# A change to a kernel

A Trainium2 kernel in raw Bass. Each change is traced through the code before it is run; then its result is given, and at the end why.

## The inputs

The reference program's inputs, by name, type and shape:

~~~text
x: float32 [16, 64, 256]
ctx_2048: float32 [16, 64, 256]
pos_BxS2: int32 [16, 64]
itok_BxS_4096_4607: int32 [16, 64]
mask_1xSxS2_ff0: float32 [1, 64, 64]
g_xattn: float32 [4]
g_ffn: float32 [4]
L0_xattn_Wi: float32 [768, 16]
L0_xattn_bi: float32 [16]
L0_xattn_Wf: float32 [768, 16]
L0_xattn_bf: float32 [16]
L0_xattn_ln_scale: float32 [256]
L0_ffn_w_gate: float32 [1024, 256]
L0_ffn_w_up: float32 [1024, 256]
L0_ffn_w_down: float32 [256, 1024]
L1_xattn_Wq: float32 [64, 64]
L1_xattn_bq: float32 [64]
L1_xattn_Wk: float32 [64, 64]
L1_xattn_bk: float32 [64]
L1_xattn_Wv: float32 [64, 64]
L1_xattn_bv: float32 [64]
L1_xattn_Wo: float32 [64, 64]
L1_xattn_bo: float32 [64]
L1_ffn_router_w: float32 [256, 8]
L1_ffn_gate_w: float32 [8, 256, 512]
L1_ffn_up_w: float32 [8, 256, 512]
L1_ffn_down_w: float32 [8, 512, 256]
L2_xattn_Wq: float32 [256, 2048]
L2_xattn_bq: float32 [2048]
L2_xattn_Wk: float32 [256, 512]
L2_xattn_bk: float32 [512]
L2_xattn_Wv: float32 [256, 512]
L2_xattn_bv: float32 [512]
L2_xattn_Wo: float32 [2048, 256]
L2_xattn_qn_w: float32 [128]
L2_xattn_kn_w: float32 [128]
L2_ffn_gate_w: float32 [16, 256]
L2_ffn_expert_up_w: float32 [16, 352, 256]
L2_ffn_expert_down_w: float32 [16, 256, 176]
L2_ffn_shared_up_w: float32 [704, 256]
L2_ffn_shared_down_w: float32 [256, 352]
L3_xattn_Wq: float32 [2048, 256]
L3_xattn_Wk: float32 [512, 256]
L3_xattn_Wv: float32 [512, 256]
L3_xattn_Wo: float32 [256, 2048]
L3_xattn_q_norm_w: float32 [128]
L3_xattn_k_norm_w: float32 [128]
L3_ffn_w_gate_up: float32 [2048, 256]
L3_ffn_w_proj: float32 [256, 1024]
~~~

## The kernel

This version passes the check below. Parts that the changes do not touch are left out, as marked.

~~~python
from contextlib import ExitStack
import numpy as np
import concourse.bass as bass
from concourse import mybir
F32 = mybir.dt.float32
BF16 = mybir.dt.bfloat16
I32 = mybir.dt.int32
ALU = mybir.AluOpType
ACT = mybir.ActivationFunctionType
AX = mybir.AxisListType
P = 128
B, S, D = 16, 64, 256
N = B * S
NT = N // P
KC = D // P
HALF = N // 2
# ... lines 17 to 22 left out
        self.sem, self.n = sem, 0
# ... lines 24 to 29 left out
        self.nc, self.at, self.end = nc, start, end
    def __call__(self, name, shape, dt):
        size = int(np.prod(shape[1:])) * (2 if dt == BF16 else 4)
        self.at = (self.at + 63) // 64 * 64
# ... lines 34 to 37 left out
class Turn:
    def __init__(self, sem, start):
        self.sem, self.start = sem, start
    def at(self, n):
        return self.sem, self.start + n
# ... lines 43 to 47 left out
def program(nc, a):
    ctx = ExitStack()
    with ctx:
        def sb(name, shape, dt=F32):
            return ctx.enter_context(nc.sbuf_tensor(name, shape, dt))
        def sem(name):
            return ctx.enter_context(nc.semaphore(name))
        xt = sb("x_tok", [P, NT, D])
        yt = sb("y_tok", [P, NT, D])
        ct = sb("ctx_tok", [P, NT, D])
        YCh = sb("ctxT_yT_hi", [P, 2, KC, N], BF16)
        YCl = sb("ctxT_yT_lo", [P, 2, KC, N], BF16)
        cTh, yTh = YCh[:, 0, :, :], YCh[:, 1, :, :]
        cTl, yTl = YCl[:, 0, :, :], YCl[:, 1, :, :]
        identf = sb("ident_f32", [P, P])
        identb = sb("ident_bf16", [P, P], BF16)
        onesb = sb("ones_bf16", [P, 2], BF16)
        onesf = sb("ones_f32", [P, P])
        gates = sb("gates", [P, 8])
        st6 = sb("ln_stats", [P, NT, 6])
        mv = sb("ln_mean_var", [P, NT, 2])
        ve = sb("ln_var_eps", [P, NT])
        rstd = sb("ln_rstd", [P, NT])
        nw_i = sb("newton_int", [P, 256], I32)
        nw_a = sb("newton_a", [P, 256])
        nw_b = sb("newton_b", [P, 256])
        m1rw = sb("kept_m1_router", [P, KC, 8])
        m1tb = sb("kept_m1_tables", [P, 96])
# ... lines 76 to 81 stand in the diff
        psb = ps[:, :, :].bitcast(BF16)
        dve_step, act_step, pool_step = Chain(sem("dve_step")), Chain(sem("act_step")), Chain(sem("pool_step"))
        pe_end = sem("pe_end")
        stage_done = sem("stage_done")
        loaded = sem("loaded")
        ident_ready = sem("ident_ready")
        y_ready = sem("y_ready")
        yT_ps = sem("yT_in_psum")
        yTh_ready = sem("yT_hi_ready")
# ... lines 91 to 97 stand in the diff
                last.then_inc(pe_end, 1)
                n_pe_end[0] += 1
                eng.wait_ge(pe_end, n_pe_end[0])
            eng.sem_inc(stage_done, 1)
        def finish(eng, k, last=None):
            done(eng, last)
            eng.wait_ge(stage_done, 4 * k)
        def rsqrt(eng, seq, out, v, shape):
            n = int(np.prod(shape))
            def view(t):
                w = t[:, 0:n]
                return w.rearrange("p (a b) -> p a b", b=shape[-1]) if len(shape) == 2 else w
            i, s, t = view(nw_i), view(nw_a), view(nw_b)
            seq(eng, eng.tensor_scalar(i, v.bitcast(I32), 1, None, ALU.logical_shift_right))
            seq(eng, eng.tensor_scalar(out.bitcast(I32), i, -1.0, RSQRT_SEED, ALU.mult, ALU.add))
            for _ in range(3):
                seq(eng, eng.tensor_tensor(s, out, out, ALU.mult))
                seq(eng, eng.scalar_tensor_tensor(t, s, -0.5, v, ALU.mult, ALU.mult))
                seq(eng, eng.scalar_tensor_tensor(out, t, 1.5, out, ALU.add, ALU.mult))
        def rsqrt_wide(eng, seq, out, v, n):
            for c in range(0, n, 256):
# ... lines 119 to 128 stand in the diff
            dve_step(e, e.tensor_scalar(ve[:, own], mv[:, own, 1], LN_EPS, None, ALU.add))
            rsqrt(e, dve_step, rstd[:, own], ve[:, own], [last - first])
            for i in range(first, last):
                e.tensor_scalar(yt[:, i, :], xt[:, i, :], mv[:, i, 0:1], rstd[:, i:i + 1],
                                ALU.subtract, ALU.mult).then_inc(y_ready, 1)
        def ln_dve(e):
            ln_tiles(e, 0, NT)
        def turn_pe(e, turn, src, ln=0):
            for b in range(4):
                cc, th = b % 2, b // 2
                for j in range(4):
                    if ln:
                        e.wait_ge(y_ready, NT * (ln - 1) + 4 * th + j + 1)
                    ins = e.transpose(ps[:, b, j * P:(j + 1) * P], src[:, 4 * th + j, cc * P:(cc + 1) * P], identf[:, :])
                ins.then_inc(yT_ps, 1)
        def turn_pe_routed(e, src, ln, route):
            def turned(b, first, last):
                cc, th = b % 2, b // 2
                for j in range(first, last):
                    e.wait_ge(y_ready, NT * (ln - 1) + 4 * th + j + 1)
                    ins = e.transpose(ps[:, b, j * P:(j + 1) * P], src[:, 4 * th + j, cc * P:(cc + 1) * P], identf[:, :])
                return ins
            for b in range(2):
                turned(b, 0, 4).then_inc(yT_ps, 1)
            for b in (2, 3):
# ... lines 154 to 177 left out
        trig = early("sin_cos", [P, 2, 2, N], F32, END - 16 * 1024)
        trig_ang = early("angles", [P, 2, N], F32, ARENA + 48 * 1024)
        trig_trn = early("turns", [P, 2, N], F32, ARENA + 56 * 1024)
        trig_red = early("reduced", [P, 2, N], F32, ARENA + 64 * 1024)
        trig_pos = early("q_positions", [P, N], I32, ARENA + 72 * 1024)
        trig_kp = early("k_positions", [P, B], I32, ARENA + 76 * 1024)
        trig_kpf = early("k_positions_f32", [P, B], F32, ARENA + 76 * 1024 + 64)
        trig_row = early("frequencies", [P, S], F32, ARENA + 76 * 1024 + 128)
        trig_col = early("frequency_column", [P, 1], F32, ARENA + 77 * 1024)
        trig_q = early("quarter_turn", [P, 1], F32, ARENA + 77 * 1024 + 64)
        trig_in = sem("trig_loaded")
        trig_f = sem("trig_ready")
        def setup_sync(e):
            e.dma_start(trig_kp[:, :], a["a3_kpos"]).then_inc(trig_in, 16)
            e.dma_start(trig_row[:, :], a["a3_rows"][0:1, 0:S].broadcast_to([P, S])).then_inc(trig_in, 16)
            e.dma_start(trig_col[:, :], a["a3_freq"]).then_inc(trig_in, 16)
            e.dma_start(trig_pos[:, :], a["itok"].unsqueeze(0).broadcast_to([P, N])).then_inc(trig_in, 16)
            e.dma_start(identf[:, :], a["ident"]).then_inc(loaded, 16)
            e.dma_start(gates[:, 0:4], a["g_xattn"].unsqueeze(0).broadcast_to([P, 4])).then_inc(loaded, 16)
            e.dma_start(gates[:, 4:8], a["g_ffn"].unsqueeze(0).broadcast_to([P, 4])).then_inc(loaded, 16)
            e.dma_start(ct[:, :, :], a["ctx"].rearrange("(t p) d -> p t d", p=P)).then_inc(loaded, 16)
            e.dma_start(xt[:, :, :], a["x"].rearrange("(t p) d -> p t d", p=P)).then_inc(loaded, 16)
            e.dma_start(a["m1_rows"].rearrange("(t p) d -> p t d", p=P),
                        a["m1_zeros"].unsqueeze(1).broadcast_to([P, TILES, D])).then_inc(m1_zero, 16)
            e.dma_start(m1rw[:, :, :], a["m1_router"].rearrange("(c p) n -> p c n", p=P)).then_inc(routers_loaded, 16)
            e.dma_start(m1tb[:, :], a["m1_tables"]).then_inc(routers_loaded, 16)
# ... lines 204 to 209 stand in the diff
            turn_pe(e, 0, ct)
            e.sem_inc(stage_done, 1)
            e.wait_ge(yT_ps, 4)
            e.wait_ge(stage_done, 4)
        def setup_act(e):
            e.wait_ge(loaded, LOADED)
            turn_act(e, 0, cTh)
            act_step(e, e.activation(gates[:, :], gates[:, :], ACT.Tanh))
            e.wait_ge(yTh_ready, 4)
            e.wait_ge(trig_f, 1)
            e.activation(trig[:, :, 0, :], trig_red[:, :, :], ACT.Sin).then_inc(trig_f, 1)
            act_step(e, e.activation(trig_red[:, :, :], trig_red[:, :, :], ACT.Abs))
            act_step(e, e.activation(trig[:, :, 1, :], trig_red[:, :, :], ACT.Sin, bias=trig_q[:, 0:1], scale=-1.0))
            e.sem_inc(trig_f, 1)
            finish(e, 1)
        TWO_PI_HI = 6.28125
        TWO_PI_LO = float(2 * np.pi - 6.28125)
        PI = 3.1415925
        def setup_dve(e):
            e.wait_ge(trig_in, 64)
            e.memset(trig_q[:, :], float(np.pi / 2))
            dve_step(e, e.tensor_copy(trig_kpf[:, :], trig_kp[:, :]))
            dve_step(e, e.tensor_tensor(trig_ang[:, 0, :].rearrange("p (b t) -> p b t", b=B), bc(trig_kpf[:, :], 2, S), bc(trig_row[:, :], 1, B), ALU.mult))
            dve_step(e, e.tensor_copy(trig_ang[:, 1, :], trig_pos[:, :]))
# ... lines 234 to 257 left out
        L0_G, L0_T = 4, N // 4
# ... lines 259 to 278 left out
        LH = m("l0_lhs_parts", [96, N], BF16)
        PP = m("l0_rhs_parts", [96, N], BF16)
        RH = m("l0_rhs_blocks", [96, 16, N], BF16)
        va = m("l0_values_1", [P, NT, NH0, DH0 + 1], F32)
        Hs = m("l0_h", [P, NT, NH0, DH0 + 1], F32)
        Qh = m("l0_q_by_head_hi", [P, KC, 2, N], BF16)
        Ql = m("l0_q_by_head_lo", [P, KC, 2, N], BF16)
# ... lines 286 to 334 left out
        def l0_pe(e):
# ... lines 336 to 338 left out
            for bank, cols in ((4, slice(32, 64)), (5, slice(0, 32))):
# ... lines 340 to 365 left out
            def scores(i):
# ... lines 367 to 372 left out
                for hh in range(2):
                    for n, (kk, q) in enumerate(((cTh, Qh), (cTl, Qh), (cTh, Ql))):
                        for g in range(4):
                            r = slice(32 * g, 32 * g + 32)
                            for b2 in range(2):
                                t = slice(64 * (2 * i + b2), 64 * (2 * i + b2) + 64)
# ... lines 379 to 381 left out
            def heads_out(i):
# ... lines 383 to 387 left out
                for h in range(NH0):
                    g, at_ = h % 8 // 2, 64 * (2 * (h // 8) + h % 2)
                    for b2 in range(2):
                        r = slice(64 * b2, 64 * b2 + 64)
# ... lines 392 to 454 left out
        def l0_dve(e):
# ... lines 456 to 460 left out
            ln_dve(e)
# ... lines 462 to 481 left out
            def parts(g):
                own, t = slice(32 * g, 32 * g + 32), slice(g * L0_T, (g + 1) * L0_T)
                for src, dst, k1, k2 in ((MP_, PP, 2, 0), (AP_, LH, 0, 1)):
                    for part in range(3):
                        ins = e.tensor_scalar(dst[32 * part:32 * part + 32, t], src[own, part, :], l0k[own, k1:k1 + 1], l0k[own, k2:k2 + 1], ALU.mult, ALU.add)
# ... lines 487 to 505 left out
            def centred(u):
                two = slice(2 * u, 2 * u + 2)
# ... lines 508 to 527 left out
            def residual(u):
                two = slice(2 * u, 2 * u + 2)
# ... lines 530 to 538 left out
                x = xt[:, two, :].rearrange("p t (h d) -> p t h d", h=NH0)
# ... lines 540 to 583 left out
        f0xT = m("f0_xT_int", [P, KC, N], BF16)
# ... lines 585 to 593 left out
        f0hd = sb("f0_hadamard", [P, P])
        f0c = sb("f0_scalars", [P, 32])
        f0m = sb("f0_absmax", [P, 4 * NT])
# ... lines 597 to 611 left out
        f0_te = sem("f0_interT_ready")
        f0_zp = sem("f0_z_in_psum")
        f0_zs = sem("f0_z_scale_ready")
        f0_rd = sem("f0_z_rounded")
        f0_z = sem("f0_z_int_ready")
# ... lines 617 to 623 left out
        def f0_pe(e):
# ... lines 625 to 642 left out
            def inter_turned(i):
                e.wait_ge(f0_bf, i + 1)
                if i:
                    e.wait_ge(f0_te, i)
# ... lines 647 to 651 left out
            def hadamard(i):
                e.wait_ge(f0_te, i + 1)
                if i:
                    e.wait_ge(f0_rd, i)
                for j in range(FJ):
                    ins = e.matmul(ps[:, 4 + j // 4, (j % 4) * P:(j % 4 + 1) * P], f0T[:, i % 2, j, :], f0hd[:, :], start=True, stop=True)
                ins.then_inc(f0_zp, 1)
            def z_turned(i):
                e.wait_ge(f0_z, i + 1)
                e.wait_ge(f0_te, min(i + 2, NT))
# ... lines 662 to 687 left out
        def f0_act(e):
# ... lines 689 to 699 left out
            def interT(i):
                e.wait_ge(f0_tp, i + 1)
                if i >= 2:
                    e.wait_ge(f0_zp, i - 1)
                e.activation(f0T[:, i % 2, :, :].rearrange("p j t -> p (j t)"), ps[:, 6:8, :].rearrange("p a b -> p (a b)"), ACT.Copy).then_inc(f0_te, 1)
            def rounded(i):
                e.wait_ge(f0_zs, i + 1)
                if i >= 2:
                    e.wait_ge(f0_z, i - 1)
                e.activation(f0z32[:, i % 2, :], ps[:, 4:6, :].rearrange("p a b -> p (a b)"), ACT.Identity,
                             scale=f0m[:, 24 + i:25 + i], bias=f0c[:, 10:11]).then_inc(f0_rd, 1)
# ... lines 711 to 726 left out
        def f0_dve(e):
            ln_dve(e)
# ... lines 729 to 767 left out
            def z_scale(i):
                zm, zs = f0m[:, 16 + i:17 + i], f0m[:, 24 + i:25 + i]
                e.wait_ge(f0_zp, i + 1)
# ... lines 771 to 775 left out
            def z_int(i):
                e.wait_ge(f0_rd, i + 1)
                if i >= 2:
                    e.wait_ge(f0_ztp, i - 1)
                e.tensor_scalar(f0zq[:, i % 2, :], f0z32[:, i % 2, :], -ROUND, 127.0, ALU.add, ALU.min).then_inc(f0_z, 1)
            def residual(i):
                e.wait_ge(f0_o, i + 1)
                e.scalar_tensor_tensor(xt[:, i, :], ps[:, 0, 0:D], f0m[:, 16 + i:17 + i], xt[:, i, :], ALU.mult, ALU.add).then_inc(f0_ou, 1)
# ... lines 784 to 823 left out
        c1_in = Turn(loaded, LOADED)
# ... lines 825 to 883 left out
        def c1_pe(e):
# ... lines 885 to 919 left out
            def scores(n):
                u, r = n // 4, slice(32 * (n % 4), 32 * (n % 4) + 32)
# ... lines 922 to 927 left out
            def scoresT(n):
                u, r = n // 4, slice(32 * (n % 4), 32 * (n % 4) + 32)
# ... lines 930 to 1037 left out
        def c1_dve(e):
# ... lines 1039 to 1041 left out
            ln_dve(e)
# ... lines 1043 to 1074 left out
            def residual(i):
                e.wait_ge(c1_full, c1_events["wo", i])
                dve_step(e, e.scalar_tensor_tensor(xt[:, i, :], ps[:, 7, 0:T1], gates[:, 1:2], xt[:, i, :], ALU.mult, ALU.add))
                e.sem_inc(c1_read, 1)
                dve_step(e, e.tensor_scalar(xt[:, i, :], xt[:, i, :], c1b[:, 5:6], None, ALU.add))
# ... lines 1080 to 1131 left out
        def moe(tag, k, ln, turn, experts, chunks, group, rw, lvl, route, use, loads_before):
# ... lines 1133 to 1142 left out
            yTf = m(tag + "_yT", [P, KC, N], F32)
            cw = m(tag + "_combine", [P, NT, 32], F32)
            cwT = m(tag + "_combineT", [96, N], BF16)
            c1_, c2_ = m(tag + "_rest", [32, N], F32), m(tag + "_part", [32, N], BF16)
# ... lines 1147 to 1168 left out
            def sync(e, ahead):
                e.wait_ge(stage_done, 4 * (k - 1))
                e.dma_start(sl[:, :], a[tag + "_rows"]).then_inc(s_in, 16)
                def load(q, s, it):
                    if not isinstance(it, int) or it > 0:
                        e.wait_ge(s_wl, q - group + 1)
                    e.dma_start(wr[:, s:s + 1, :], a[tag + "_w"][bass.ds(q, 1), :, :].rearrange("q p n -> p q n")).then_inc(s_w[s], 16)
# ... lines 1176 to 1196 left out
            def pe(e):
# ... lines 1198 to 1204 left out
                e.wait_ge(routers_loaded, ROUTERS_LOADED)
# ... lines 1206 to 1213 left out
                def down(n, s, half, b, first):
                    e.wait_ge(s_hl, n + 1)
                    for j in range(4):
                        i = 4 * half + j
                        o = ps[:, i // 2, (i % 2) * D:(i % 2 + 1) * D]
                        t = slice(j * P, (j + 1) * P)
                        for x, (l, r) in enumerate(((hh, wh), (hl, wh), (hh, wl))):
                            ins = e.matmul(o, l[:, b, t], r[:, s, 2 * D:3 * D], start=(first and i % 2 == 0 and x == 0), stop=False,
                                           skip_group_check=True)
                    ins.then_inc(s_d, 1)
                def body(it):
                    for n_ in range(steps):
# ... lines 1226 to 1228 left out
                        tk = slice(half * HALF, (half + 1) * HALF)
# ... lines 1230 to 1250 left out
                        if not fresh or n_ >= shared:
                            e.matmul(ps[:, 6 + n_ % 2, :], sl[:, bass.ds(q * P, P)], cwT[:, tk], start=True, stop=True).then_inc(s_r, 1)
# ... lines 1253 to 1282 left out
            def dve(e):
                ln_tiles(e, NT - 1, NT)
                turn_dve(e, turn, yTh, yTl)
                e.wait_ge(routers_loaded, ROUTERS_LOADED)
# ... lines 1287 to 1320 left out
                for b in range(4):
                    dve_step(e, e.tensor_tensor(xt[:, 2 * b:2 * b + 2, :], xt[:, 2 * b:2 * b + 2, :],
# ... lines 1323 to 1390 left out
            dve_step(e, e.tensor_tensor(pr, pr, sel, ALU.mult))
            shared_h(4)
            dve_step(e, e.tensor_reduce(sm, pr, AX.X, ALU.add))
            dve_step(e, e.tensor_scalar(sm, sm, 1e-20, None, ALU.add))
            dve_step(e, e.reciprocal(sm, sm))
            dve_step(e, e.tensor_scalar(sm, sm, gates[:, 6:7], None, ALU.mult))
            dve_step(e, e.tensor_tensor(cw[:, :, 0:16], pr, sm.unsqueeze(2).broadcast_to(t16), ALU.mult))
            shared_h(5)
        SATURATED = float(24 * np.log(2))
        TILES = N // P + 8 - 1
        W1 = 3 * 1024
        m = Map(nc, ARENA, END - 8 * W1 * 4)
        m1yg = m("m1_rows_by_expert", [P, TILES, D], F32)
        over_yT = (m.at + 63) // 64 * 64
        m1yT = m("m1_yT", [P, KC, N], F32)
        m1og = nc.alloc_sbuf_tensor_at("m1_rows_back", [P, NT, D], F32, offset=over_yT)
        m1sg = m("m1_silu", [P, 2, 512], F32)
        m1h = m("m1_h", [P, 2, 512], F32)
        m1xT = m("m1_tileT", [P, 2, KC, P], F32)
        m1hT = m("m1_hT", [P, 2, 4, P], F32)
        m1l, m1eq = m("m1_logits", [P, 64], F32), m("m1_ties", [P, 64], F32)
        m1one = m("m1_one_hot", [P, 64], F32)
        m1in, m1at = m("m1_counts", [P, 64], F32), m("m1_slots", [P, 64], F32)
        m1mx, m1pr, m1mm = m("m1_max", [P, NT], F32), m("m1_prob", [P, NT], F32), m("m1_first", [P, NT], F32)
        m1tl, m1ct, m1bs = m("m1_tiles", [P, 8], F32), m("m1_tiles_sum", [P, 8], F32), m("m1_base", [P, 8], F32)
# ... lines 1416 to 1421 stand in the diff
        f3w = YCh[:, :, :, :].rearrange("p r k n -> p (r k n)").bitcast(F32)
        f3b, f3m = (YCl[:, r, :, :].rearrange("p k n -> p (k n)") for r in range(2))
        free = yt[:, :, :].rearrange("p t d -> p (t d)").bitcast(BF16)
        f3t = (nc.alloc_sbuf_tensor_at("f3_ternary_even", [P, 2048], BF16, offset=over_yT)[:, :], m("f3_ternary", [P, 2048], BF16)[:, :])
        f3o = free[:, 2048:4096]
        f3sc, f3sb, f3th = m("f3_scales", [P, 32], F32), m("f3_scales_bf16", [P, 32], BF16), m("f3_thresholds", [P, 32], F32)
        f3_in = sem("f3_loaded")
        f3_b = sem("f3_w_rounded")
        f3_q = sem("f3_w_ternary")
        f3_te = sem("f3_wT_ready")
        f3_st = sem("f3_wT_stored")
        m1_wl = sem("m1_w_loaded")
        m1_zero = sem("m1_rows_zeroed")
        m1_lg = Turn(l0_g, 2)
        m1_mx = Turn(l0_f, 1)
        m1_ex = Turn(l0_l, 1)
        m1_one = Turn(f0_x, 2)
        m1_cnt = Turn(f0_tot, 0)
        m1_slot = Turn(f0_sc, 1)
        m1_out = sem("m1_rows_scattered")
        m1_yl = [sem(f"m1_rows_loaded{i}") for i in range(3)]
        m1_xp = Turn(f0_xp, KC)
        m1_xt = Turn(f0_xT, KC)
        m1_gu = Turn(f0_gu, 2 * NT)
        m1_si = Turn(f0_si, NT)
        m1_h = Turn(f0_us, NT)
        m1_hp = Turn(f0_ztp, NT)
        m1_ht = Turn(f0_zt, NT)
# ... lines 1450 to 1456 stand in the diff
        def m1_weights(e):
            e.wait_ge(stage_done, 12)
            for x in range(1, 8):
                e.dma_start(m1w[:, x * W1:(x + 1) * W1], a["m1_w"][x, :, :]).then_inc(m1_wl, 16)
        def f3_load(e, r):
            src = a["f3_proj"] if r == 2 else a["f3_gate_up"][r * FI:(r + 1) * FI, :]
            e.dma_start(f3w.rearrange("p (t c) -> p t c", c=FI if r == 2 else D), src.rearrange("(t p) c -> p t c", p=P)).then_inc(f3_in, 16)
        def m1_sync(e, ahead):
            e.wait_ge(stage_done, 16)
            e.dma_start(m1w[:, 0:W1], a["m1_w"][0, :, :]).then_inc(m1_wl, 16)
            f3_load(e, 0)
            e.wait_ge(f3_b, 1)
            f3_load(e, 1)
            e.wait_ge(m1_out, 16 * NT)
# ... lines 1471 to 1476 stand in the diff
                    e.dma_start(a["f3_prepared"][:, 2048 * (t // 5):2048 * (t // 5 + 1)], f3o).then_inc(f3_st, 16)
# ... lines 1478 to 1486 stand in the diff
                for i in range(4 * half, 4 * half + 4):
                    for kc in range(KC):
                        ins = e.matmul(ps[:, 4, i * 8:(i + 1) * 8], m1yT[:, kc, i * P:(i + 1) * P], m1rw[:, kc, :],
                                       start=(kc == 0), stop=(kc == KC - 1))
                ins.then_inc(m1_lg.sem, 1)
            e.wait_ge(routers_loaded, ROUTERS_LOADED)
            turn_pe_routed(e, yt, 4, route)
            e.wait_ge(*m1_one.at(1))
            e.matmul(ps[:, 5, 0:64], onesf[:, :], m1one[:, :], start=True, stop=True)
            e.matmul(ps[:, 6, 0:64], m1up[:, :], m1one[:, :], start=True, stop=True).then_inc(m1_cnt.sem, 1)
            def tile_turned(t):
                e.wait_ge(m1_yl[t // 5], 16)
                if t:
                    e.wait_ge(*m1_xt.at(t))
                for kc in range(KC):
                    ins = e.transpose(ps[:, 0, kc * P:(kc + 1) * P], m1yg[:, t, kc * P:(kc + 1) * P], identf[:, :])
                q = f3_chunk(t)
                if q is not None:
                    e.wait_ge(f3_q, q // 4 + 1)
                    if q:
                        e.wait_ge(f3_te, q)
                    for k in range(4):
                        j = 4 * (q % 2) + k
                        at_ = j * D + (q // 2 % 2) * P if q < 8 else (k % 2) * FI + (2 * (q - 8) + k // 2) * P
                        ins = e.transpose(psb[:, 0, 512 + k * P:512 + (k + 1) * P], f3t[q // 4 % 2][:, at_:at_ + P], identb[:, :])
                ins.then_inc(m1_xp.sem, 1)
            def gate_up(t):
                own = e.value_load(m1ei[0:1, t:t + 1], min_val=0, max_val=7 * W1)
# ... lines 1515 to 1517 left out
                for kc in range(KC):
                    for r in range(2):
                        ins = e.matmul(ps[:, 1 + 2 * r + t % 2, :], m1xT[:, t % 2, kc, :], m1w[:, bass.ds(own + (2 * r + kc) * 512, 512)],
                                       start=(kc == 0), stop=(kc == KC - 1))
                ins.then_inc(m1_gu.sem, 1)
                return own
# ... lines 1524 to 1530 left out
            def down(t, own):
                e.wait_ge(*m1_ht.at(t + 1))
                if t >= 2:
                    e.wait_ge(m1_ot, t - 1)
                for c in range(4):
                    ins = e.matmul(ps[:, 6 + t % 2, 0:D], m1hT[:, t % 2, c, :], m1w[:, bass.ds(own + 2048 + c * D, D)],
# ... lines 1537 to 1542 left out
            for n in range(TILES + 2):
                if n < TILES:
                    owners[n] = gate_up(n)
                if n + 1 < TILES:
                    tile_turned(n + 1)
                if 1 <= n <= TILES:
# ... lines 1549 to 1554 left out
        def m1_act(e, context_act):
# ... lines 1556 to 1573 left out
            e.activation(m1pr[:, :], m1mx[:, :], ACT.Exp, scale=-1.0).then_inc(m1_ex.sem, 1)
# ... lines 1575 to 1581 left out
            for t in range(TILES):
# ... lines 1583 to 1590 left out
            hT(TILES - 1)
            e.wait_ge(*m1_ht.at(TILES))
# ... lines 1593 to 1596 left out
        def m1_dve(e):
# ... lines 1598 to 1604 left out
            e.wait_ge(routers_loaded, ROUTERS_LOADED)
# ... lines 1606 to 1624 left out
            dve_step(e, e.tensor_copy(m1pi[:, :], m1pf[:, :]))
            e.sem_inc(m1_slot.sem, 1)
            dve_step(e, e.tensor_tensor(m1cm[:, :, :], m1ct[:, :].unsqueeze(1).broadcast_to([P, TILES, 8]),
                                        m1tb[:, 72:72 + TILES].unsqueeze(2).broadcast_to([P, TILES, 8]), ALU.is_le))
            dve_step(e, e.tensor_reduce(m1ef[:, :], m1cm[:, :, :], AX.X, ALU.add))
            dve_step(e, e.tensor_scalar(m1ei[:, 0:TILES], m1ef[:, :], 7.0, float(W1), ALU.min, ALU.mult))
            e.sem_inc(m1_slot.sem, 1)
            e.wait_ge(*m1_ex.at(1))
            dve_step(e, e.tensor_scalar(m1pr[:, :], m1pr[:, :], 1.0, None, ALU.add))
            dve_step(e, e.reciprocal(m1pr[:, :], m1pr[:, :]))
            dve_step(e, e.tensor_scalar(m1pr[:, :], m1pr[:, :], gates[:, 5:6], None, ALU.mult))
# ... lines 1636 to 1657 left out
            def tile_copied(t):
                e.wait_ge(*m1_xp.at(t + 1))
                q = f3_chunk(t)
                if q is not None:
                    if q % 4 == 0 and q:
                        e.wait_ge(f3_st, 16 * (q // 4))
                    e.tensor_copy(f3o[:, 512 * (q % 4):512 * (q % 4 + 1)], psb[:, 0, 512:1024]).then_inc(f3_te, 1)
                if t >= 2:
                    e.wait_ge(*m1_gu.at(t - 1))
                e.tensor_copy(m1xT[:, t % 2, :, :], ps[:, 0, 0:D].rearrange("p (c t) -> p c t", c=KC)).then_inc(m1_xt.sem, 1)
            def out_copied(t):
                e.wait_ge(*m1_dn.at(t + 1))
                e.tensor_copy(m1yg[:, t, :], ps[:, 6 + t % 2, 0:D]).then_inc(m1_ot, 1)
            f3_steps(0, range(5))
            tile_copied(0)
            for t in range(TILES):
                if t + 1 < TILES:
                    tile_copied(t + 1)
                e.wait_ge(*m1_si.at(t + 1))
                if t >= 2:
                    e.wait_ge(*m1_hp.at(t - 1))
                e.tensor_tensor(m1h[:, t % 2, :], ps[:, 3 + t % 2, :], m1sg[:, t % 2, :], ALU.mult).then_inc(m1_h.sem, 1)
                if t >= 2:
                    out_copied(t - 2)
                if t in F3_AT:
# ... lines 1683 to 1694 stand in the diff
            e.wait_ge(*m1_slot.at(1))
# ... lines 1696 to 1704 stand in the diff
        A2_W = 2 * NT
        def a2_sem(name):
            return Turn(attention_sems[name], EARLY.get(name, 0))
        def a3_sem(name):
            return Turn(attention_sems[name], EARLY.get(name, 0) + A2_TOTALS[name])
        A2_AHEAD, A2_OUT = 7, 7
        A2_SLOTS = range(-A2_AHEAD, 4 * NT + A2_OUT + 1)
        m = Map(nc, ARENA, END - 56 * 1024)
        a2wo = m("a2_wo", [P, HQ, D], F32)
        a2kt = m("a2_kT", [P, 2, HK, P], F32)
        a2qT = m("a2_qT", [P, 2, QQ, 512], F32)
        a2qs = m("a2_q_squares", [P, QQ, 512], F32)
        a2kf = m("a2_k_biased", [P, 512], F32)
        a2ksq = m("a2_k_squares", [P, 512], F32)
        a2kn = m("a2_k", [P, 512], F32)
        a2sc = m("a2_probs", [P, 3, 512], F32)
        a2pt = m("a2_probsT", [P, 2, 512], F32)
        a2at = m("a2_outT", [P, 2, HQ, 2, S], F32)
        a2c = m("a2_columns", [P, 32], F32)
        a2row = m("a2_bias_row", [P, 512], F32)
        a2msk = m("a2_mask", [P, S], F32)
        a2half = m("a2_minus_half", [P, 16], F32)
        a2kss = m("a2_k_square_sums", [P, HK], F32)
        a2rk = m("a2_k_rstd", [P, HK], F32)
        a2qss = m("a2_q_square_sums", [P, 2, 16], F32)
# ... lines 1730 to 1739 left out
        a2_kvw = Turn(f0_in, 64)
# ... lines 1741 to 1758 left out
        def a2_ahead(e):
            e.wait_ge(*m1_dn.at(TILES))
# ... lines 1761 to 1794 left out
        def a2_context_act(e):
            a2_tokens_copied(e, 0)
            for x in range(NT + A2_EARLY_V):
                i, r = x % NT, x // NT
                own = a2v[:, i, :, :].rearrange("p j d -> p (j d)") if r else a2kw[:, i, :]
                e.wait_ge(*a2_kp.at(x + 1))
                e.activation(own, ps[:, x % 4, :], ACT.Copy).then_inc(a2_cr, 1)
        def a2_pe(e):
# ... lines 1803 to 1821 left out
            def heads_out(w):
# ... lines 1823 to 1828 left out
                for j in range(2):
                    for b2 in range(2):
                        r = slice(S * b2, S * b2 + S)
# ... lines 1832 to 1905 left out
        def a2_act(e):
# ... lines 1907 to 1918 left out
                e.wait_ge(*a2_kTp.at(i + 1))
                if i >= 2:
                    e.wait_ge(*a2_s.at(2 * i - 2))
                e.activation(a2kt[:, i % 2, :, :], ps[:, 5, :].rearrange("p (j t) -> p j t", j=HK), ACT.Copy, scale=a2c[:, 18:19]).then_inc(a2_kT.sem, 1)
            def exponentials(w):
                e.wait_ge(*a2_mx.at(w + 1))
                for c in range(8):
                    own = a2sc[:, w % 3, c * S:(c + 1) * S]
                    ins = e.activation(own, own, ACT.Exp, bias=a2mx[:, w % 3, c:c + 1], accum_out=a2sm[:, w % 3, c:c + 1])
                ins.then_inc(a2_ex.sem, 1)
            def key_squares(i):
                e.wait_ge(*a2_kr.at(i + 1))
                if i:
                    e.wait_ge(*a2_ks.at(i))
                e.activation(a2ksq[:, :], a2kf[:, :], ACT.Square, scale=float(1.0 / np.sqrt(np.float32(HD)))).then_inc(a2_k2.sem, 1)
            for n in A2_SLOTS:
                if a2_group(n, 1 - A2_AHEAD) is not None:
                    query_squares(n + A2_AHEAD - 1)
                if a2_pair(n, 2) is not None:
                    key_squares(a2_pair(n, 2))
                if a2_unit(n, 3) is not None:
                    probsT(a2_unit(n, 3))
                if a2_pair(n, 1) is not None:
                    keysT(a2_pair(n, 1))
                if a2_unit(n, 0) is not None:
# ... lines 1944 to 1950 stand in the diff
                e.wait_ge(*a2_sp.at(4 * i + 4))
                if i >= 2:
                    e.wait_ge(*a2_rq.at(i - 1))
                e.tensor_scalar(a2qss[:, i % 2, :], ps[:, 7, D:D + 16], HD * 1e-6, None, ALU.add).then_inc(a2_sr.sem, 1)
            def queries(g):
                i, j = g // 4, g % 4
                v4 = "p (b h t) -> p b h t"
                e.wait_ge(*a2_qp.at(g + 1))
                if i >= 2:
                    e.wait_ge(*a2_s.at(2 * (i - 2) + j // 2 + 1))
                bias = bc(a2c[:, 4 * j:4 * j + 4], 1, 2).unsqueeze(3).broadcast_to([P, 2, 4, S])
                e.tensor_tensor(a2qT[:, i % 2, j, :].rearrange(v4, b=2, h=4), ps[:, 6, :].rearrange(v4, b=2, h=4), bias, ALU.add).then_inc(a2_q.sem, 1)
            def maxima(w):
                full = [P, 8, S]
                v = a2sc[:, w % 3, :].rearrange("p (c t) -> p c t", c=8)
                e.wait_ge(*a2_s.at(w + 1))
                e.wait_ge(*a2_rq.at(w // 2 + 1))
                if w >= 3:
                    e.wait_ge(*a2_pTp.at(w - 2))
                rq = a2rq[:, w // 2 % 2, (w % 2) * 8:(w % 2) * 8 + 8]
                e.tensor_tensor(v, ps[:, 0, :].rearrange("p (c t) -> p c t", c=8), rq.unsqueeze(2).broadcast_to(full), ALU.mult).then_inc(a2_sd.sem, 1)
                e.wait_ge(*a2_sd.at(w + 1))
                dve_step(e, e.tensor_tensor(v, v, a2msk[:, :].unsqueeze(1).broadcast_to(full), ALU.add))
                dve_step(e, e.tensor_reduce(a2mx[:, w % 3, :], v, AX.X, ALU.max))
                e.tensor_scalar(a2mx[:, w % 3, :], a2mx[:, w % 3, :], -1.0, None, ALU.mult).then_inc(a2_mx.sem, 1)
# ... lines 1976 to 2012 left out
            def residual(i):
                e.wait_ge(*a2_wp.at(i + 1))
                e.scalar_tensor_tensor(xt[:, i, :], ps[:, 7, 0:D], gates[:, 2:3], xt[:, i, :], ALU.mult, ALU.add).then_inc(a2_res.sem, 1)
# ... lines 2016 to 2099 left out
        a3tr = a3_over("sin_cos", [P, 2, 2, N], F32, a3_over_ang)
# ... lines 2101 to 2301 left out
        def a3_dve(e):
            ln_dve(e)
# ... lines 2304 to 2375 left out
            def residual(i):
                e.wait_ge(*a3_wp.at(i + 1))
                e.scalar_tensor_tensor(xt[:, i, :], ps[:, 7, 0:D], gates[:, 3:4], xt[:, i, :], ALU.mult, ALU.add).then_inc(a3_res.sem, 1)
# ... lines 2379 to 2454 left out
        def f3_pe(e):
# ... lines 2456 to 2458 left out
            def down(n, c, half, b, first):
                e.wait_ge(f3_hl, n + 1)
                e.wait_ge(f3_sl, n + 1)
                for j in range(4):
                    i = 4 * half + j
                    t = slice(j * P, (j + 1) * P)
                    for x, l in enumerate((f3qh, f3ql)):
                        e.matmul(ps[:, 6, i:i + 1], l[:, b, t], onesb[:, 0:1], start=(first and i == 0 and x == 0), stop=False,
                                 skip_group_check=True)
                    for x, l in enumerate((f3hh, f3hl)):
                        ins = e.matmul(ps[:, i // 2, (i % 2) * D:(i % 2 + 1) * D], l[:, b, t], f3P[:, c, :],
                                       start=(first and i % 2 == 0 and x == 0), stop=False, skip_group_check=True)
                ins.then_inc(f3_d, 1)
            def body(it):
                fresh = isinstance(it, int)
                for n_ in range(F3_STEPS):
                    n, half = F3_STEPS * it + n_, n_ % 2
                    tk = slice(half * HALF, (half + 1) * HALF)
                    for r, bank, done, ahead, filled in ((0, (4, 7)[n_ % 2], f3_si, 1, f3_g), (1, 5, f3_h, 0, f3_u)):
                        if not fresh or n_ > ahead:
                            e.wait_ge(done, n - ahead)
                        for kc in range(KC):
                            w = f3T[:, r, kc, bass.ds((2 * it + n_ // 2) * P, P)]
# ... lines 2482 to 2484 left out
                    if not fresh or n_ > 1:
                        m_ = (n_ - 2) % F3_STEPS
                        c = 2 * it + n_ // 2 - 1
                        down(n - 2, c if fresh else bass.ds(c, 1), half, m_, fresh and n_ < 4)
# ... lines 2489 to 2511 left out
        def f3_dve(e):
# ... lines 2513 to 2538 left out
            for i in range(NT):
                ins = e.scalar_tensor_tensor(xt[:, i, :], ps[:, i // 2, (i % 2) * D:(i % 2 + 1) * D], f3r[:, i:i + 1], xt[:, i, :],
# ... lines 2541 to 2563 left out
        def _(e):
# ... lines 2565 to 2568 left out
            e.dma_start(a["out"].rearrange("(t p) d -> p t d", p=P), xt[:, :, :]).then_inc(x_stored, 16)
# ... lines 2570 to 2590 left out
def bf16_bits(v):
    return (np.ascontiguousarray(v, dtype=np.float32).view(np.uint32) >> 16).astype(np.uint16)
def constants():
    c = {}
    c["ident"] = np.eye(P, dtype=np.float32)
    start = (np.arange(N) % S == 0)
    c["l0_rows"] = np.stack([np.where(start, 0.0, 1.0), np.where(start, -3e38, 0.0)]).astype(np.float32)[:, :N // 4]
    p = np.arange(P)
    c["l0_head_masks"] = (p[:, None] // 16 % 2 == np.arange(2)[None, :]).astype(np.float32)
    r = p % 32
    c["l0_delta"] = (r[:96, None] % 16 == np.arange(16)[None, :]).astype(np.float32)
    c["l0_part_factors"] = np.stack([r < 16, r >= 16, -1.0 * (r >= 16)], 1).astype(np.float32)
    t, s = p % S, np.arange(512) % S
# ... lines 2604 to 2606 left out
        h = np.block([[h, h], [h, -h]])
    c["hadamard"] = h
    d = p % 8
    theta = (1.0 / 10000.0 ** (np.arange(0, 4, 2, dtype=np.float32) / 4)).astype(np.float32)
    angle = (np.arange(D, dtype=np.float32)[None, :] * theta[d % 2][:, None]).astype(np.float32)
    turned = (d < 4)[:, None]
    sign = np.where(d < 2, -1.0, 1.0)[:, None]
    c["c1_rope"] = np.stack([np.where(turned, np.cos(angle), 1.0), np.where(turned, sign * np.sin(angle), 0.0)]).astype(np.float32)
    sel = np.zeros((P, 4, 4, P), np.float32)
    for g in range(4):
        for j in range(4):
            for k in range(8):
                src = 8 * (4 * g + j) + k
                for block, (q, key) in enumerate(((0, 2), (0, 3), (1, 2))):
                    sel[src, q, g, 32 * j + 8 * block + k] = 1
                    sel[src, key, g, 32 * j + 8 * block + k] = 1
    c["c1_sel"] = bf16_bits(sel)
    one = np.zeros((P, P), np.float32)
    one[0, 24::32] = one[0, 25::32] = 1
    c["c1_one"] = bf16_bits(one)
    r = np.arange(32)
    c["c1_pick"] = np.stack([p[:, None] == 32 * (r // 8) + r % 8, p[:, None] == 32 * (r // 8) + 8], 1).astype(np.float32)
    row = np.concatenate([np.arange(8, 0, -1), (np.arange(4)[None, :] < np.arange(4)[:, None]).ravel(),
                          (np.arange(16)[None, :] < np.arange(16)[:, None]).ravel()])
    c["moe_tables"] = np.tile(row.astype(np.float32), (P, 1))
# ... lines 2632 to 2637 stand in the diff
def moe_chunks(gate, up, down):
    n = -(-gate.shape[1] // P)
    pad = n * P - gate.shape[1]
    gate, up = (np.pad(w, ((0, 0), (0, pad))).reshape(KC, P, n, P).transpose(2, 1, 0, 3).reshape(n, P, D) for w in (gate, up))
    down = np.pad(down, ((0, pad), (0, 0))).reshape(n, P, D)
    return np.pad(np.concatenate([gate, up, down], 2), ((0, 2), (0, 0), (0, 0)))
def layout(i):
    f = {k: np.asarray(v) for k, v in i.items()}
    o = {"x": f["x"].reshape(N, D), "ctx": f["ctx_2048"].reshape(N, D), "g_xattn": f["g_xattn"], "g_ffn": f["g_ffn"]}
    wi, wf = f["L0_xattn_Wi"], f["L0_xattn_Wf"]
    o["l0_gates"] = np.concatenate([wi, wi, wf, wf], 1)
    o["l0_bias"] = np.stack([np.tile(f["L0_xattn_b" + n], 8) for n in "if"], 1)
    o["l0_ln_scale"] = f["L0_xattn_ln_scale"]
    o["f0_gate"], o["f0_up"], o["f0_down"] = (f["L0_ffn_" + n].T for n in ("w_gate", "w_up", "w_down"))
    turn = np.arange(64).reshape(8, 8)[:, [2, 3, 0, 1, 4, 5, 6, 7]].ravel()
    def blocks(w):
        z = np.zeros((P, P), w.dtype)
        z[:64, :64] = z[64:, 64:] = w.T
        return z
    wq, wk, wv, wo = (f["L1_xattn_W" + n] for n in "qkvo")
    o["c1_w"] = np.stack([blocks(w) for w in (wq, wq[turn], wk, wk[turn], wv, wo)])
    bq, bk, bv, bo = (f["L1_xattn_b" + n] for n in "qkvo")
    o["c1_b"] = np.stack([np.concatenate([b, b]) for b in (bq, bq[turn], bk, bk[turn], bo, np.zeros_like(bo))], 1)
    o["c1_bv"] = np.concatenate([bv, bv])
    o["m1_router"] = f["L1_ffn_router_w"]
# ... lines 2663 to 2672 left out
    o["a2_wq"], o["a2_wk"], o["a2_wv"], o["a2_wo"] = (f[q + "W" + n] for n in "qkvo")
    o["a2_bk"] = f[q + "bk"]
    o["a2_mask"] = f["mask_1xSxS2_ff0"][0]
    o["a2_cols"] = np.concatenate([f[q + "bq"].reshape(16, P).T, column(f[q + "qn_w"]), column(f[q + "kn_w"]), np.zeros((P, 2), np.float32),
                                   f[q + "bv"].reshape(4, P).T], 1)
    o["a3_wq"], o["a3_wk"], o["a3_wv"], o["a3_wo"] = (f[kv + "W" + n].T for n in "qkvo")
    o["f3_gate_up"], o["f3_proj"] = f["L3_ffn_w_gate_up"], f["L3_ffn_w_proj"]
    o["itok"] = f["itok_BxS_4096_4607"].reshape(N)
    o["a3_kpos"] = np.concatenate([f["pos_BxS2"], f["itok_BxS_4096_4607"]], 1).T
    qn, kn = f[kv + "q_norm_w"], f[kv + "k_norm_w"]
    inv_freq = (1.0 / 10000.0 ** (np.arange(0, P, 2, dtype=np.float32) / P)).astype(np.float32)
    sign = np.where(np.arange(P) < 64, -1.0, 1.0).astype(np.float32)
    o["a3_freq"] = np.tile(inv_freq, 2)[:, None]
    o["a3_rows"] = np.stack([np.tile(inv_freq, 2), kn, np.roll(kn, 64)])
    o["a3_cols"] = np.pad(np.stack([qn, np.roll(qn, 64), kn, np.roll(kn, 64), np.tile(inv_freq, 2), sign], 1), ((0, 0), (0, 14)))
    return o
def kernel(**inputs):
    import concourse.bacc as bacc
    from concourse.bass_utils import run_bass_kernel_spmd
    nc = bacc.Bacc("TRN2", target_bir_lowering=False, num_devices=1)
    arrays, aps = {}, {}
    for name, v in {**layout(inputs), **constants()}.items():
        v = np.ascontiguousarray(v)
        arrays[name] = v
        ap = nc.dram_tensor(name, v.shape, mybir.dt.from_np(v.dtype), kind="ExternalInput").ap()
# ... lines 2698 to 2705 stand in the diff
    return r.results[0]["out"].reshape(B, S, D)
~~~

## The check

Each version is built for the chip and then run in the instruction-level simulator with its race detector on. The run must end, and the outputs must be finite and agree with the reference within bounds. A version can fail by a data race, a semaphore race, a deadlock, NaN or inf, wrong values, a read of memory that it has not written, or a refusal by the build. The simulator fills memory that was never written with NaN and refuses most reads of bytes that still belong to an earlier tile.

## Change 1, to the kernel above

~~~diff
--- before.py
+++ after.py
@@ -76,6 +76,7 @@
         m1up = sb("kept_m1_earlier", [P, P])
         m2rw = sb("kept_m2_router", [P, KC, 16])
         m2tb = sb("kept_moe_tables", [P, 280])
+        m1tk = sb("kept_token_numbers", [P, NT], I32)
         ARENA = 64 * 1024
         END = 206 * 1024
         ps = ctx.enter_context(nc.psum_tensor("psum", [P, 8, 512], F32))
@@ -91,7 +92,8 @@
         yTl_ready = sem("yT_lo_ready")
         x_stored = sem("x_stored")
         routers_loaded = sem("routers_loaded")
-        ROUTERS_LOADED = 16 * 5
+        ROUTERS_LOADED = 16 * 6
+        m1_none = sem("m1_row_tokens_filled")
         n_pe_end = [0]
         def done(eng, last=None):
             if last is not None:
@@ -119,10 +121,12 @@
                 w = min(256, n - c)
                 rsqrt(eng, seq, out[:, c:c + w], v[:, c:c + w], [w])
         def ln_tiles(e, first, last):
-            own = slice(first, last)
             for i in range(first, last):
                 ins = e.bn_stats(st6[:, i, :], xt[:, i, :])
             dve_step(e, ins)
+            ln_from_stats(e, first, last)
+        def ln_from_stats(e, first, last):
+            own = slice(first, last)
             for i in range(first, last):
                 ins = e.bn_aggr(mv[:, i, :], st6[:, i, :])
             dve_step(e, ins)
@@ -204,6 +208,8 @@
             e.dma_start(m1up[:, :], a["m1_earlier"]).then_inc(routers_loaded, 16)
             e.dma_start(m2rw[:, :, :], a["m2_router"].rearrange("(c p) n -> p c n", p=P)).then_inc(routers_loaded, 16)
             e.dma_start(m2tb[:, :], a["moe_tables"]).then_inc(routers_loaded, 16)
+            e.dma_start(m1tk[:, :], a["m1_tokens"]).then_inc(routers_loaded, 16)
+            e.dma_start(a["m1_row_token"], a["m1_no_token"]).then_inc(m1_none, 16)
         LOADED = 16 * 5
         def setup_pe(e):
             e.wait_ge(loaded, LOADED)
@@ -1416,6 +1422,7 @@
         m1cm, m1ef = m("m1_passed", [P, TILES, 8], F32), m("m1_owner_f32", [P, TILES], F32)
         m1ei, m1pf = m("m1_owner", [P, 16], I32), m("m1_slot_f32", [P, NT], F32)
         m1pi = m("m1_slot", [P, NT], I32)
+        m1rt = m("m1_token_of_row", [P, TILES], I32)
         m1w = nc.alloc_sbuf_tensor_at("m1_w", [P, 8 * W1], F32, offset=END - 8 * W1 * 4)
         FI = 1024
         F3_Q = 12
@@ -1450,7 +1457,9 @@
         m1_dn = Turn(f0_o, NT)
         m1_ot = sem("m1_out_tile_ready")
         m1_st = sem("m1_out_tiles_stored")
-        m1_ga = [sem(f"m1_rows_gathered{i}") for i in range(2)]
+        m1_ids = Turn(sem("m1_tokens_scattered"), 0)
+        m1_rt = Turn(m1_none, 16)
+        m1_ga = [Turn(f0_rd, NT), Turn(f0_zp, NT), Turn(f0_z, NT), Turn(f0_te, NT)]
         F3_AT = {1: (1, (0,)), 2: (1, (1, 2)), 3: (1, (3, 4)), 6: (2, (0,)), 7: (2, (1, 2)), 8: (2, (3, 4))}
         def f3_chunk(t):
             return t - t // 5 if t % 5 < 4 else None
@@ -1471,6 +1480,8 @@
             for g in range(3):
                 e.dma_start(m1yg[:, 5 * g:5 * g + 5, :],
                             a["m1_rows"][5 * g * P:(5 * g + 5) * P, :].rearrange("(t p) d -> p t d", p=P)).then_inc(m1_yl[g], 16)
+            e.wait_ge(*m1_ids.at(16 * NT))
+            e.dma_start(m1rt[:, :], a["m1_row_token"].rearrange("(t p) n -> p (t n)", p=P), allow_slow_non_contiguous=True).then_inc(m1_rt.sem, 16)
             for t in range(TILES):
                 if t % 5 == 1:
                     e.wait_ge(f3_te, 4 * (t // 5) + 4)
@@ -1478,9 +1489,10 @@
                 if t == 3:
                     e.wait_ge(f3_b, 4)
                     f3_load(e, 2)
-                e.wait_ge(m1_ot, t + 1)
-                e.dma_start(a["m1_back"][t * P:(t + 1) * P, :], m1yg[:, t, :]).then_inc(m1_st, 16)
             ahead(e)
+            e.wait_ge(m1_st, 16 * TILES)
+            for g in range(4):
+                e.dma_start(m1og[:, 2 * g:2 * g + 2, :], a["m1_back"][2 * g * P:(2 * g + 2) * P, :].rearrange("(t p) d -> p t d", p=P)).then_inc(m1_ga[g].sem, 16)
         def m1_pe(e, context_pe):
             def route(half):
                 e.wait_ge(yTh_ready, 8 + 2 * half + 2)
@@ -1683,12 +1695,16 @@
                     f3_steps(*F3_AT[t])
             out_copied(TILES - 2)
             out_copied(TILES - 1)
-            for i in range(NT):
-                if i % 4 == 0:
-                    e.wait_ge(m1_ga[i // 4], 64)
-                ins = e.scalar_tensor_tensor(xt[:, i, :], m1og[:, i, :], m1pr[:, i:i + 1], xt[:, i, :], ALU.mult, ALU.add)
+            for g in range(4):
+                e.wait_ge(*m1_ga[g].at(16))
+                for i in (2 * g, 2 * g + 1):
+                    ins = e.scalar_tensor_tensor(xt[:, i, :], m1og[:, i, :], m1pr[:, i:i + 1], xt[:, i, :], ALU.mult, ALU.add)
+                dve_step(e, ins)
+                for i in (2 * g, 2 * g + 1):
+                    ins = e.bn_stats(st6[:, i, :], xt[:, i, :])
             dve_step(e, ins)
             e.wait_ge(f3_st, 16 * 3)
+            ln_from_stats(e, 0, NT)
             finish(e, 5)
         def m1_pool(e):
             e.wait_ge(m1_zero, 16)
@@ -1696,9 +1712,14 @@
             e.wait_ge(y_ready, 4 * NT)
             for i in range(NT):
                 e.indirect_dma_start(a["m1_rows"], bass.IndirectOffsetOnAxis(m1pi[:, i:i + 1], 0), yt[:, i, :], None).then_inc(m1_out, 16)
-            e.wait_ge(m1_st, 16 * TILES)
+            e.wait_ge(m1_none, 16)
+            e.wait_ge(routers_loaded, ROUTERS_LOADED)
             for i in range(NT):
-                e.indirect_dma_start(m1og[:, i, :], None, a["m1_back"], bass.IndirectOffsetOnAxis(m1pi[:, i:i + 1], 0)).then_inc(m1_ga[i // 4], 16)
+                e.indirect_dma_start(a["m1_row_token"], bass.IndirectOffsetOnAxis(m1pi[:, i:i + 1], 0), m1tk[:, i:i + 1], None).then_inc(m1_ids.sem, 16)
+            e.wait_ge(*m1_rt.at(16))
+            for t in range(TILES):
+                e.wait_ge(m1_ot, t + 1)
+                e.indirect_dma_start(a["m1_back"], bass.IndirectOffsetOnAxis(m1rt[:, t:t + 1], 0), m1yg[:, t, :], None).then_inc(m1_st, 16)
             finish(e, 5)
         HQ, HK, HD = 16, 4, P
         QQ = HQ // HK
@@ -1944,7 +1965,6 @@
                     exponentials(a2_unit(n, 0))
             finish(e, 6)
         def a2_dve(e):
-            ln_dve(e)
             e.wait_ge(*a2_in.at(64))
             dve_step(e, e.tensor_scalar(a2c[:, 18:19], a2c[:, 16:17], a2c[:, 17:18], None, ALU.mult))
             def square_sums(i):
@@ -2632,6 +2652,8 @@
     row = np.concatenate([np.arange(8, 0, -1), np.arange(64) % 8 != 0, np.arange(15)])
     c["m1_tables"] = np.tile(np.pad(row, (0, 96 - len(row))).astype(np.float32), (P, 1))
     c["m1_earlier"] = (p[:, None] < p[None, :]).astype(np.float32)
+    c["m1_tokens"] = (np.arange(NT)[None, :] * P + p[:, None]).astype(np.int32)
+    c["m1_no_token"] = (N + np.arange(15 * P))[:, None].astype(np.int32)
     c["m1_zeros"] = np.zeros((P, D), np.float32)
     c["m2_rows"] = bf16_bits(np.arange(96)[:, None] % 32 == np.where(np.arange(25 * P) < 3 * P, 31, np.arange(-3 * P, 22 * P) // 176)[None, :])
     return c
@@ -2698,8 +2720,9 @@
         aps[name] = ap.bitcast(BF16) if v.dtype == np.uint16 else ap
     aps["a3_trig"] = nc.dram_tensor("a3_trig", (P, 2, 2, N), F32, kind="Internal").ap()
     aps["f3_prepared"] = nc.dram_tensor("f3_prepared", (P, 12 * 512), BF16, kind="Internal").ap()
-    for name in ("m1_rows", "m1_back"):
-        aps[name] = nc.dram_tensor(name, (15 * P, D), F32, kind="Internal").ap()
+    aps["m1_rows"] = nc.dram_tensor("m1_rows", (15 * P, D), F32, kind="Internal").ap()
+    aps["m1_back"] = nc.dram_tensor("m1_back", (N + 15 * P, D), F32, kind="Internal").ap()
+    aps["m1_row_token"] = nc.dram_tensor("m1_row_token", (15 * P, 1), I32, kind="Internal").ap()
     aps["out"] = nc.dram_tensor("out", (N, D), F32, kind="ExternalOutput").ap()
     program(nc, aps)
     r = run_bass_kernel_spmd(nc, [arrays], core_ids=[0])
~~~

### Trace

1. The hunks in diff order.
 - `m1tk` [P, 8] I32 is added as a kept tile.
 - `ROUTERS_LOADED` goes from 80 to 96; semaphore `m1_none` is new.
 - `ln_tiles` is split: `bn_stats`, then `ln_from_stats`.
 - `setup_sync` gains two DMAs: `m1tk`, and the fill of DRAM `m1_row_token`.
 - `m1rt` [P, 15] I32 joins the m1 map.
 - `m1_ids` is a new semaphore, `m1_rt` is a Turn on `m1_none` from 16, and `m1_ga` becomes four Turns on `f0_rd`, `f0_zp`, `f0_z`, `f0_te` from 8.
 - `m1_sync` loads `m1rt`, drops the stores to `m1_back`, and after `ahead(e)` loads `m1og` in four parts.
 - `m1_dve` does the residual in pairs with `bn_stats`, then the layer norm.
 - `m1_pool` scatters token numbers, then each output tile; the gathers go.
 - `a2_dve` loses `ln_dve(e)`.
 - `constants` gains two tables; DRAM `m1_back` grows to 1024 + 1920 rows and `m1_row_token` (1920, 1) appears.

2. Do the six router loads match 96? `m1rw`, `m1tb`, `m1up`, `m2rw`, `m2tb`, `m1tk` each add 16 to `routers_loaded`: 96. Every printed waiter uses the constant, so no one waits on a partial total.

3. Space in the m1 map. It runs from 65536 to (206 - 96) KiB = 112640, so 47104 bytes. `m1yg` 15360, `m1yT` 8192, `m1sg` 4096, `m1h` 4096, `m1xT` 2048, `m1hT` 4096 give 37888. The two logits tiles, one-hot, counts and slots are 5 x 256: 39168. Six small tiles at 64 each: 39552. `m1cm` 480 rounds to 512: 40064. `m1ef`, `m1ei`, `m1pf`, `m1pi` at 64 each: 40320. `m1rt` 64: 40384. `f3_ternary` 4096, then 128 + 64 + 128: 44800. It fits with 2304 bytes left. `m1tk` adds 32 bytes below ARENA, where printed tiles total about 48 KiB.

4. Are the row numbers right? `m1_tokens[p, i]` is 128i + p, and `yt[:, i, :]` on partition p holds that same token, scattered to slot `m1pi[p, i]`. So after the token scatter, `m1_row_token[slot]` names the token; unused slots keep 1024 + slot from `m1_no_token`. `m1rt[p, t]` reads row 128t + p through `"(t p) n -> p (t n)"`, matching partition p of `m1yg[:, t, :]`. Row 1919 unused gives 2943, the last row of 2944. All indices are distinct, as the Trainium skill's DMA page requires within one scatter. `m1og` pair g reads rows 256g to 256g + 255 as t, p: the right tokens for i = 2g, 2g + 1. Each of 1024 tokens has a slot, so every row read was written.

5. Is the fill ordered against the token scatter? Pool does `e.wait_ge(m1_none, 16)` and the routers wait before scattering. Sync then waits `m1_ids.at(16 * NT)` = 128, the full sum of eight DMAs, before loading `m1rt`, which takes `m1_none` from 16 to 32. Pool waits 32. The first wait of 16 cannot be met by the second DMA, because that DMA follows scatters which follow the wait.

6. Pool tile loop. Trip 0: `m1_ot` >= 1, out of `out_copied(0)`; then a scatter from `m1yg[:, 0, :]`. Middle t = 7: `m1_ot` >= 8. Last t = 14: >= 15, reached by `out_copied(TILES - 1)`, which runs before DVE waits for anything from pool. Fifteen scatters bring `m1_st` to 240, the whole sum sync waits for. No partial count is relied on.

7. Do the borrowed semaphores start at 8? `f0_zp` rises once per `hadamard(i)`, `f0_te` per `interT`, `f0_rd` per `rounded`, `f0_z` per `z_int`: 8 each, given loops over NT. DVE waits 24 on each, after one DMA of 16. The old f0 waits reach at most 8 and lie stages earlier. The DMA page advises a dedicated semaphore at 0 on first DMA use and waits at multiples of 16; here the base is 8 from compute engines. A full single DMA per semaphore still means all 16 increments arrived, so 24 is exact. Whether a builder check objects is not shown. Hidden c1 and attention lines could also use these names; nothing printed does.

8. Deadlock through sync? Before the loop sync needs only `m1_out`, `f3_b`, `m1_ids`, none of which needs the later sync work. In the loop, t = 1, 6, 11 wait `f3_te` 4, 8, 12, met at `tile_copied(3)`, `(8)`, `(13)`; t = 3 issues `f3_load(e, 2)` after `f3_b` 4. `ahead(e)` then runs, and only afterwards the `m1og` loads that DVE needs for `finish(e, 5)`. If `ahead` waited on stage 5's end there would be a cycle. `a2_ahead` begins with `m1_dn.at(TILES)`, a mid-stage event; its remaining lines are left out.

9. The removed block took `m1_ot` waits from sync. `f3_load(e, 2)` used to follow `m1_ot` 3; its own `f3_b` 4 wait stays, though what that counts is unseen. `ahead` used to follow `m1_ot` 15. With `m1_dn.at(15)`, PE has finished reading `m1w`, `m1xT`, `m1hT`; what remains is DVE's copy into `m1yg` and the tile scatters. The former stores of `m1yg` and the gathers through `m1pi` were likewise still pending when `ahead` started on the printed waits. `m1rt` sits directly after `m1pi`, at ARENA + 40320, inside `a2qs`, which is named for the stage a2 squares; those follow DVE's wait chain through `m1_st`.

10. `m1og` overlays `m1yT` and the even ternary tile. Its load follows `m1_st` 240, hence `m1_ot` 15 and `m1_dn` 15, after every transpose of `f3t` on PE, so no reader remains.

11. DVE ending. For g = 0: wait 24, two residual updates, `dve_step` on the second, then two `bn_stats` reading the new `xt`. The step supplies a wait, one of the cures that the vector page names for a same-engine read-after-write. After g = 3 the outer `dve_step` covers the last `bn_stats`. `ln_from_stats` then writes `yt`; `f3o` lies in bytes 4096 to 8191 of `yt`, and `e.wait_ge(f3_st, 16 * 3)` stands before it. The pool scatters of `yt` ended at `m1_out` 128, upstream of every tile.

12. Does moving the norm upset `y_ready`? It reaches 40 before rather than after `finish(e, 5)`; the waits are >= and the total is unchanged. `rstd` and Newton scratch are rewritten only by DVE on the printed lines.

13. Legality: the indirect scatters take the form of the existing one. The merge `(t n)` with n = 1 has steps 128 and 1; the flag `allow_slow_non_contiguous=True` admits its 4-byte runs. Whether the rearrange accepts the unit dimension is not stated.

14. Nothing printed fails. The riskiest new access is the `m1og` read of scattered `m1_back`, closed by `e.wait_ge(m1_st, 16 * TILES)`. Residual doubt lies in hidden `ahead` lines, the borrowed semaphores and the unit-dimension merge. A pass is expected.

Verdict before the run: it passes the check (chance of passing: 73 in 100).

### Result

The version passed the check.

## Why change 1 passed

A near version failed with a semaphore race:

~~~text
SemaphoreRace: SP (I-294) waits for semaphore $226 m1_rows_scattered >= 128, which can be met by Pool (I-14881) (incremented it to 16), Pool (I-14884) (incremented it to 32), Pool (I-14887) (incremented it to 48), Pool (I-14890) (incremented it to 64), Pool (I-14893) (incremented it to 80), Pool (I-14896) (incremented it to 96), Pool (I-14899) (incremented it to 112), Pool (I-14902) (incremented it to 128) and also by Pool (I-14907) (incremented it to 144), Pool (I-14910) (incremented it to 160), Pool (I-14913) (incremented it to 176), Pool (I-14916) (incremented it to 192), Pool (I-14919) (incremented it to 208), Pool (I-14922) (incremented it to 224), Pool (I-14925) (incremented it to 240) [cut]
~~~

From that version to this one:

~~~diff
--- before.py
+++ after.py
@@ -1458,7 +1458,7 @@
         m1_ot = sem("m1_out_tile_ready")
         m1_st = sem("m1_out_tiles_stored")
-        m1_ids = Turn(m1_out, 16 * NT)
+        m1_ids = Turn(sem("m1_tokens_scattered"), 0)
         m1_rt = Turn(m1_none, 16)
-        m1_ga = [Turn(sem("m1_rows_back_loaded0"), 0), Turn(sem("m1_rows_back_loaded1"), 0), Turn(f0_z, NT), Turn(f0_te, NT)]
+        m1_ga = [Turn(f0_rd, NT), Turn(f0_zp, NT), Turn(f0_z, NT), Turn(f0_te, NT)]
         F3_AT = {1: (1, (0,)), 2: (1, (1, 2)), 3: (1, (3, 4)), 6: (2, (0,)), 7: (2, (1, 2)), 8: (2, (3, 4))}
         def f3_chunk(t):
~~~

The easiest place to break was the count that releases the row loads. `m1_sync` does `e.wait_ge(m1_out, 16 * NT)`, 128, before reading `m1_rows`. Pool then scatters eight token columns. Between the two groups Pool waits only `m1_none` 16 and `routers_loaded`; neither follows the SP wait or the row scatters' increments that it counts.

The line that keeps it right is `m1_ids = Turn(sem("m1_tokens_scattered"), 0)`: `m1_out` ends at 128 and the token scatters count from 0 to 128 elsewhere.

In the near version `m1_ids = Turn(m1_out, 16 * NT)` made them add to `m1_out`. The message shows SP's wait for `m1_rows_scattered >= 128` open both to the increments reaching 16 to 128 and to those reaching 144 to 240, where the text is cut; the code's eighth would reach 256.

The rule comes from the message: no later increment that is ordered neither after a wait nor after the increments it counted may be able to meet it. The Trainium skill's DMA page gives the chip's reason: DMAs in flight on one semaphore can fill its count before an earlier one has landed. Rows read too early is the likely harm, not run.

`m1_rt = Turn(m1_none, 16)` is sound: its second increment follows `m1_ids`, whose scatters follow Pool's wait for 16.

The switch of two `m1_ga` entries is not blamed by the message.

The trace in hindsight. The forecast was right. Step 5 decided it: it takes `m1_ids` as a full 128 and orders both increments of `m1_none`. It never asks whether the token scatters could meet the earlier `m1_out` wait, the near version's fault, and step 14 ranks the `m1_back` read as riskiest instead.

Step 8 is false in "Before the loop sync needs only `m1_out`, `f3_b`, `m1_ids`": `m1_sync` also opens with `e.wait_ge(stage_done, 16)`. The no-cycle finding stands.

Step 6 is false in "which runs before DVE waits for anything from pool": `tile_copied(5)` waits `f3_st` 16, and sync issues that store only after its `m1_ids` wait on Pool's token scatters. Those scatters need nothing from the tile loop, so `m1_ot` still reaches 15.

Step 9's "those follow DVE's wait chain through `m1_st`" rests on left-out lines, as does step 8 on the rest of `ahead`.

The pass settles, for this checker, the borrowed semaphores, the unit-dimension rearrange and the hidden `ahead` lines.

To carry over. When a change adds DMAs that could count on an existing semaphore, list every earlier wait on it and check that each new increment that the wait does not count is ordered after that wait or after the increments it counted; otherwise the later completions can meet it.
